# Spacing of the second batch's projection and split pieces among the lead-in score steps

A Trainium2 kernel in raw Bass, reviewed for correctness before it was run.

## The reference

~~~python
import numpy as np
import jax
import jax.numpy as jnp
def _softmax(x, axis=-1):
    return jax.nn.softmax(x, axis=axis)
def _gelu(x):
    return jax.nn.gelu(x, approximate=True)
def _silu(x):
    return jax.nn.silu(x)
def _sigmoid(x):
    return jax.nn.sigmoid(x)
def _layernorm(x, axis=-1, eps=1e-05):
    m = jnp.mean(x, axis=axis, keepdims=True)
    v = jnp.var(x, axis=axis, keepdims=True)
    return (x - m) / jnp.sqrt(v + eps)
def _scatter_add(tgt, idx, src, axis=0):
    return tgt.at[idx].add(src)
def _segment_sum(src, seg, n):
    return jax.ops.segment_sum(src, seg, n)
kernel_name = 'mk_sandwich_d1_jaxref_r8_fcfe86'
def setup_inputs(seed: int=0):
    np.random.seed(seed)
    _w = jnp.asarray
    def _L0_attn_setup():
        import jax, jax.numpy as jnp
        import numpy as np
        B, S, IN_DIM, D_MODEL, NUM_HEADS = (4, 256, 128, 128, 16)
        HEAD_DIM = D_MODEL // NUM_HEADS
        CAUSAL = True
        NEG = -9000000000000000.0
        def _xavier(key, shape):
            fan_out, fan_in = shape
            limit = (6.0 / (fan_in + fan_out)) ** 0.5
            return jax.random.uniform(key, shape, jnp.float32, -limit, limit)
        key = jax.random.key(seed)
        ks = jax.random.split(key, 5)
        x = jax.random.normal(ks[0], (B, S, IN_DIM), jnp.float32)
        Wq = _xavier(ks[1], (D_MODEL, IN_DIM))
        Wk = _xavier(ks[2], (D_MODEL, IN_DIM))
        Wv = _xavier(ks[3], (D_MODEL, IN_DIM))
        Wo = _xavier(ks[4], (D_MODEL, D_MODEL))
        bq = jnp.zeros((D_MODEL,), jnp.float32)
        bk = jnp.zeros((D_MODEL,), jnp.float32)
        bv = jnp.zeros((D_MODEL,), jnp.float32)
        bo = jnp.zeros((D_MODEL,), jnp.float32)
        return {'x': x, 'Wq': Wq, 'bq': bq, 'Wk': Wk, 'bk': bk, 'Wv': Wv, 'bv': bv, 'Wo': Wo, 'bo': bo}
    _L0_attn_in = _L0_attn_setup()
    def _L0_ffn_setup():
        import jax, jax.numpy as jnp
        import numpy as np
        B, N, C, H, REG = (1, 2309, 128, 16, 5)
        D = C // H
        key = jax.random.key(seed)
        k0, k1, k2, k3 = jax.random.split(key, 4)
        x = jax.random.normal(k0, (B, N, C), dtype=jnp.float32)
        g_info = jax.random.normal(k1, (12, 2, C), dtype=jnp.float32)
        W_qkv = jax.random.normal(k2, (C, 3 * C), dtype=jnp.float32) * 0.02
        W_proj = jax.random.normal(k3, (C, C), dtype=jnp.float32) * 0.02
        b_proj = jnp.zeros((C,), dtype=jnp.float32)
        return {'x': x, 'g_info': g_info, 'W_qkv': W_qkv, 'W_proj': W_proj, 'b_proj': b_proj}
    _L0_ffn_in = _L0_ffn_setup()
    _d = {'L0_attn_x': _L0_attn_in['x'], 'L0_attn_Wq': _L0_attn_in['Wq'], 'L0_attn_bq': _L0_attn_in['bq'], 'L0_attn_Wk': _L0_attn_in['Wk'], 'L0_attn_bk': _L0_attn_in['bk'], 'L0_attn_Wv': _L0_attn_in['Wv'], 'L0_attn_bv': _L0_attn_in['bv'], 'L0_attn_Wo': _L0_attn_in['Wo'], 'L0_attn_bo': _L0_attn_in['bo'], 'L0_ffn_g_info': _L0_ffn_in['g_info'], 'L0_ffn_W_qkv': _L0_ffn_in['W_qkv'], 'L0_ffn_W_proj': _L0_ffn_in['W_proj'], 'L0_ffn_b_proj': _L0_ffn_in['b_proj']}
    _x0 = _d['L0_attn_x']
    _d['L0_attn_x'] = jax.random.normal(jax.random.fold_in(jax.random.key(seed), 1), (8, 512, 128), dtype=_x0.dtype)
    del _x0
    return _d
def reference(L0_attn_x, L0_attn_Wq, L0_attn_bq, L0_attn_Wk, L0_attn_bk, L0_attn_Wv, L0_attn_bv, L0_attn_Wo, L0_attn_bo, L0_ffn_g_info, L0_ffn_W_qkv, L0_ffn_W_proj, L0_ffn_b_proj):
    def _L0_attn_ref(x, Wq, bq, Wk, bk, Wv, bv, Wo, bo):
        import jax, jax.numpy as jnp
        import numpy as np
        B, S, IN_DIM, D_MODEL, NUM_HEADS = (4, 256, 128, 128, 16)
        HEAD_DIM = D_MODEL // NUM_HEADS
        CAUSAL = True
        NEG = -9000000000000000.0
        def _xavier(key, shape):
            fan_out, fan_in = shape
            limit = (6.0 / (fan_in + fan_out)) ** 0.5
            return jax.random.uniform(key, shape, jnp.float32, -limit, limit)
        batch, seq, _ = x.shape
        q = x @ Wq.T + bq
        k = x @ Wk.T + bk
        v = x @ Wv.T + bv
        def split(t):
            return t.reshape(batch, seq, NUM_HEADS, HEAD_DIM).transpose(0, 2, 1, 3)
        q, k, v = (split(q), split(k), split(v))
        scores = jnp.einsum('bhqd,bhkd->bhqk', q, k) / jnp.sqrt(jnp.float32(HEAD_DIM))
        if CAUSAL:
            mask = jnp.tril(jnp.ones((seq, seq), bool))
            scores = jnp.where(mask, scores, jnp.float32(NEG))
        attn = jax.nn.softmax(scores, axis=-1)
        out = jnp.einsum('bhqk,bhkd->bhqd', attn, v)
        out = out.transpose(0, 2, 1, 3).reshape(batch, seq, D_MODEL)
        return out @ Wo.T + bo
    def _L0_ffn_ref(x, g_info, W_qkv, W_proj, b_proj):
        import jax, jax.numpy as jnp
        import numpy as np
        B, N, C, H, REG = (1, 2309, 128, 16, 5)
        D = C // H
        Bx, Nx, Cx = x.shape
        scale = D ** (-0.5)
        qkv = (x @ W_qkv).reshape(Bx, Nx, 3, H, D)
        q, k, v = (qkv[:, :, 0], qkv[:, :, 1], qkv[:, :, 2])
        g_layer = g_info[0].reshape(-1, H, D)
        q_g = g_layer[0]
        q_pure = q[:, REG:]
        q_n = q_pure / jnp.linalg.norm(q_pure, axis=-1, keepdims=True)
        qg_n = q_g / jnp.linalg.norm(q_g, axis=-1, keepdims=True)
        sim = (qg_n[None, None] * q_n).sum(-1).mean(-1)
        sim = (sim - sim.min()) / (sim.max() - sim.min())
        pos = sim > 0.9
        logits = jnp.einsum('bqhd,bkhd->bhqk', q * scale, k)
        def masked_attn(tok_mask):
            key_mask = jnp.concatenate([jnp.ones((Bx, REG), bool), tok_mask], axis=1)
            l = jnp.where(key_mask[:, None, None, :], logits, -jnp.inf)
            a = jax.nn.softmax(l, axis=-1)
            return jnp.einsum('bhqk,bkhd->bqhd', a, v)
        x_pos = masked_attn(pos)
        x_neg = masked_attn(~pos)
        reg_out = (x_pos[:, :REG] + x_neg[:, :REG]) * 0.5
        tok_out = jnp.where(pos[:, :, None, None], x_pos[:, REG:], x_neg[:, REG:])
        out = jnp.concatenate([reg_out, tok_out], axis=1).reshape(Bx, Nx, Cx)
        return out @ W_proj + b_proj
    x = L0_attn_x
    x = x + _layernorm(_L0_attn_ref(_layernorm(x, axis=-1), L0_attn_Wq, L0_attn_bq, L0_attn_Wk, L0_attn_bk, L0_attn_Wv, L0_attn_bv, L0_attn_Wo, L0_attn_bo), axis=-1)
    x = x + _layernorm(_L0_ffn_ref(_layernorm(x, axis=-1), L0_ffn_g_info, L0_ffn_W_qkv, L0_ffn_W_proj, L0_ffn_b_proj), axis=-1)
    return x
_drawn_inputs = setup_inputs
def setup_inputs(seed=0):
    import zlib
    import numpy as np
    out = dict(_drawn_inputs(seed))
    spreads = {'L0_attn_bq': (0.0, 0.1),
     'L0_attn_bk': (0.0, 0.1),
     'L0_attn_bv': (0.0, 0.1),
     'L0_attn_bo': (0.0, 0.1),
     'L0_ffn_b_proj': (0.0, 0.1)}
    factors = {}
    for name, (base, spread) in spreads.items():
        noise = np.random.default_rng([zlib.crc32(name.encode()), seed]).standard_normal(out[name].shape)
        drawn = base * np.exp(spread * noise) if base else spread * noise
        out[name] = jnp.asarray(drawn.astype(out[name].dtype))
    for name, factor in factors.items():
        out[name] = (out[name] * factor).astype(out[name].dtype)
    return out
~~~

## The kernel before

This version passed the check below.

Parts that the change does not touch are left out, as marked.

~~~python
from contextlib import ExitStack
import concourse.bass as bass
from concourse import mybir
F32 = mybir.dt.float32
BF16 = mybir.dt.bfloat16
U32 = mybir.dt.uint32
I32 = mybir.dt.int32
ALU = mybir.AluOpType
ACT = mybir.ActivationFunctionType
AX = mybir.AxisListType
B, S, D, H, HD = 8, 512, 128, 16, 8
REG = 5
NB = S // 128
PAIRS, QUADS = H // 2, H // 4
TERMS = 6
MASK_ROW = 2 * TERMS * HD
MAX_ROW = MASK_ROW + 2
ROWS = MAX_ROW + 3
VW = 32
SCALE = 1.0 / float(HD) ** 0.5
BIG = 1.0e30
EPS = 1e-5
RSQRT_BITS = float(0x5f3759df)
XQ = H * REG
STEPS = 2 * QUADS
TURNS = B // 2
START = 16
TERMS_OF = (((0, 2), (1, 3, 4), (5,)), ((0, 3), (1, 2, 5), (4,)))
STORED_AT = (1, 0, 2)
class Steps:
    def __init__(self, eng, sem, base=0):
        self.eng, self.sem, self.base, self.n = eng, sem, base, 0
    def done(self, ins):
        ins.then_inc(self.sem, 1)
        self.n += 1
    def settle(self):
        self.eng.wait_ge(self.sem, self.base + self.n)
def score_uses(causal):
    if not causal:
        return [(i, [g], S) for i in range(NB) for g in range(4)]
    return ([(3, [g], 512) for g in range(4)] + [(2, [g], 384) for g in range(4)]
            + [(1, [0, 1], 256), (1, [2, 3], 256), (0, [0, 1, 2, 3], 128)])
def exp_uses(causal, kb):
    queries = S - 128 * kb if causal else S
    together = min(4, 512 // queries)
    return [(range(h, h + together), queries) for h in range(0, 4, together)]
SIM = ("sim_qg", "sim_qq", "sim_sums", "sim_root0", "sim_root1", "sim_root2")
def prepared(stats, norm, q, two):
    pieces = [("xn_stats0", stats), ("xn_stats1", stats + 1), ("xn0", norm[0]), ("xn1", norm[1]), ("xT", q - 1), ("q", q),
              ("k", q + 1)] + [("qbd", q + 1)] * two + [("tok", q + 2)]
    pieces += [("split%d" % n, q + 1 + n) for n in range(6)]
    return pieces + ([("sx", q + 3)] + [(k, q + 3 + n) for n, k in enumerate(SIM)]) * two
def posted(first):
    return [("reg", first), ("oT", first + 1), ("y", first + 2), ("y_stats0", first + 2), ("y_stats1", first + 3),
            ("x_new0", first + 5), ("x_new1", first + 6)]
SLOTS = 4 * STEPS
PREP1_EVEN = prepared(0, (3, 4), 6, False)
POST_ODD = posted(3)
PREP2_ODD = prepared(9, (12, 12), 14, True)
PREP1_ODD = prepared(13, (16, 17), 22, False)
POST_EVEN = posted(19)
PREP2_EVEN = prepared(25, (28, 28), 30, True)
NEG_EVEN = [("n_add", 9), ("n_max", 10), ("n_exp", 11), ("n_eT", 12), ("n_o", 13), ("n_sum", 14)]
NEG_ODD = [("n_add", 25), ("n_max", 26), ("n_exp", 27), ("n_eT", 28), ("n_o", 29), ("n_sum", 30)]
SPLITS = [("split%d" % n) for n in (0, 3, 1, 4, 2, 5)]
LAST_ORDER = [(0, "tok"), (1, "reg"), (1, "oT")] + [(0, "split%d" % n) for n in range(6)] + [
    (0, "sx"), (1, "y"), (1, "y_stats0"), (1, "y_stats1"), (1, "x_new0"), (1, "x_new1"), (1, "xn_stats0"), (1, "xn_stats1"),
    (0, "sim_qg"), (0, "sim_qq"), (1, "xn0"), (1, "xn1"), (1, "xT")] + [(0, k) for k in SIM[2:]] + [
    (1, "tok"), (1, "q"), (1, "k"), (1, "sim_qg"), (1, "sim_qq")] + [(1, k) for k in SPLITS] + [
    (1, k) for k in SIM[2:]] + [(1, "qbd"), (1, "sx")]
SIGNALS = ("st_ready exp_done tri_done s_ready max_done split split_step mT_psum mT_ready max_row0 max_row1 "
           "pv_done pv_read oT_psum rec_done o_done qk_load0 qk_load1 qk_late0 qk_late1 v_ready0 v_ready1 "
           "dve_step pow_done xn_ready xT_psum xT_ready qk_psum qk_read tok_psum tok_read part_done0 part_done1 stored0 stored1 "
           "qbd_ready sx_psum sx_read sim_pool sim_dve post_psum post_read y_psum y_read x_done reg_step out_done "
           "n_step n_exp n_eT_psum n_eT_read n_o_psum n_o_read n_sum_psum n_sum_read").split()
RINGS = {"work": 4, "st": 3}
BANK_READ = {"ST": "exp_done", "S": "max_done", "mT": "mT_ready", "OT": "o_done", "xT": "xT_ready", "q": "qk_read", "k": "qk_read", "tok": "tok_read",
             "sx": "sx_read", "oT": "post_read", "y": "y_read", "n_eT": "n_eT_read", "n_o": "n_o_read",
             "n_sum": "n_sum_read"}
MAXIMA_AT = {False: [range(4 * kb, 4 * kb + 4) for kb in range(NB)],
             True: [range(0, 3), range(3, 6), range(6, 8), range(8, 11)]}
class Step:
    def __init__(self, kind, m=0, kb=0, batch=0, two=False, use=0):
        self.kind, self.m, self.kb, self.batch, self.two, self.use = kind, m, kb, batch, two, use
def work_of(pieces, batch, two, slot=None):
    return [Step(k, batch=batch, two=two) for k, at in pieces if slot is None or at == slot]
def turn_steps(causal, first, last):
    steps = []
    load_at = {0: 1, 16: 2}
    if causal and first:
        load_at = {2: 1, 16: 2}
    for m in range(STEPS):
        for kb in range(NB):
            slot = 4 * m + kb
            load = [Step(k, batch=load_at[slot]) for k in ("load", "lay")
                    ] if slot in load_at and not (last and load_at[slot] == 2) else []
            steps += load[0:1]
            others = [Step("ST", m, kb, use=n) for n in range(len(exp_uses(causal, kb)))]
            if slot > 0 or not first:
                others.append(Step("PV", (slot - 1) // 4, (kb - 1) % 4))
            maxima = [] if last and m + 2 >= STEPS else [Step("S", m + 2, use=n) for n in MAXIMA_AT[causal][kb]]
            placed = [(n / len(maxima), 0, n) for n in range(len(maxima))] + [((n + 0.5) / len(others), 1, n)
                                                                             for n in range(len(others))]
            steps += [(maxima, others)[which][n] for _, which, n in sorted(placed)]
            steps += load[1:2]
            if kb == 1 and not (last and m + 1 == STEPS):
                steps.append(Step("mT", m + 1))
            if kb == 2 and (m > 0 or not first):
                steps.append(Step("OT", m - 1))
            if causal and not first:
                steps += work_of(PREP2_EVEN, -2, True, slot + SLOTS)
            if causal and not last:
                steps += work_of(PREP1_EVEN, 2, False, slot)
            if not first:
                steps += work_of(POST_ODD, -1, True, slot) + (work_of(PREP2_ODD, -1, True, slot) if causal else [])
            if causal and not last:
                steps += work_of(PREP1_ODD, 3, False, slot)
            if not causal:
                steps += work_of(NEG_EVEN, 0, True, slot) + work_of(NEG_ODD, 1, True, slot)
            steps += work_of(POST_EVEN, 0, True, slot) + (work_of(PREP2_EVEN, 0, True, slot) if causal else [])
    return steps
def ahead_steps(causal):
    steps = []
    if causal:
        steps = [Step(k) for k, _ in PREP1_EVEN if k not in SPLITS] + [Step(k) for k in SPLITS]
    steps += [Step("load", batch=0), Step("lay", batch=0)]
    steps += work_of([(k, at) for k, at in PREP1_ODD if at < 22], 1, False) if causal else []
    between = work_of([(k, at) for k, at in PREP1_ODD if at >= 22], 1, False) if causal else []
    n_uses = len(score_uses(causal))
    for n in range(2 * n_uses):
        steps.append(Step("S", n // n_uses, use=n % n_uses))
        steps += between[n - 6:n - 5] if n >= 6 else []
        if n == n_uses + 3:
            steps.append(Step("mT", 0))
    return steps
def after_steps(causal):
    steps = [Step("PV", -1, NB - 1), Step("OT", -1)]
    if not causal:
        return steps + work_of(POST_ODD, 1, True)
    left = [k for k, at in PREP2_EVEN if at >= SLOTS]
    return steps + [Step(k, batch=b, two=True) for b, k in LAST_ORDER if b or k in left]
def counts(step, causal):
    k, two = step.kind, step.two
    if k == "ST":
        return {"st_ready": 1, "exp_done": 1, "tri_done": int(causal and step.use == len(exp_uses(causal, step.kb)) - 1)}
    if k == "S":
        over = int(step.use == len(score_uses(causal)) - 1)
        return {"s_ready": 1, "max_done": 1, "split": over, "split_step": 4 * over}
    if k == "PV":
        return {"pv_done": 1, "pv_read": int(step.kb == 3)}
    if k == "mT":
        return {"mT_psum": 1, "mT_ready": 1, "max_row%d" % (step.m % 2): 16}
    if k.startswith("split"):
        n = int(k[5:])
        return {"part_done%d" % (n // 3): 1, "stored%d" % (n // 3): 16 * len(TERMS_OF[n // 3][STORED_AT[n % 3]])}
    return {
        "OT": {"oT_psum": 1, "rec_done": 1, "o_done": 1},
        "load": {"qk_load%d" % (step.batch % 2): 16 * (3 if causal else 5),
                 "qk_late%d" % (step.batch % 2): 16 * (3 if causal else 4)},
        "lay": {"v_ready%d" % (step.batch % 2): 1},
        "xn_stats0": {"dve_step": NB},
        "xn_stats1": {"dve_step": NB + 1, "pow_done": 1},
        "xn0": {"xn_ready": NB // 2},
        "xn1": {"xn_ready": NB // 2},
        "xT": {"xT_psum": 1, "xT_ready": 1},
        "q": {"qk_psum": 1, "qk_read": 2},
        "k": {"qk_psum": 1, "qk_read": 2},
        "tok": {"tok_psum": 1 + two, "tok_read": 1 + two},
        "qbd": {"qbd_ready": 1},
        "sx": {"sx_psum": 1, "sx_read": 1},
        "sim_qg": {"sim_pool": 1},
        "sim_qq": {"sim_pool": 1},
        "sim_sums": {"sim_dve": 2},
        "sim_root0": {"sim_dve": 4},
        "sim_root1": {"sim_dve": 3},
        "sim_root2": {"sim_dve": 5},
        "n_add": {"n_step": 1},
        "n_max": {"n_step": 2},
        "n_exp": {"n_exp": 1},
        "n_eT": {"n_eT_psum": 1, "n_eT_read": 1, "n_step": 1},
        "n_o": {"n_o_psum": 1, "n_o_read": 1},
        "n_sum": {"n_sum_psum": 1, "n_sum_read": 1},
        "reg": {} if causal else {"reg_step": 2},
        "oT": {"post_psum": 1, "post_read": 1},
        "y": {"y_psum": 1, "y_read": 1},
        "y_stats0": {"dve_step": NB},
        "y_stats1": {"dve_step": NB + 1, "pow_done": 1},
        "x_new0": {"dve_step": NB // 2},
        "x_new1": {"dve_step": NB // 2, "x_done": 1, "out_done": 0 if causal else 16},
    }[k]
def banks_of(step, causal):
    k = step.kind
    return 1 + step.two if k == "tok" else int(k in BANK_READ)
class Part:
    def __init__(self, steps, causal, before, rings, tails=()):
        self.tails = tails
        self.steps, self.start, self.causal = steps, before, causal
        self.before, self.banks, self.by = [], [], {}
        local, rings = dict.fromkeys(SIGNALS, 0), dict(rings)
        for n, step in enumerate(steps):
            self.before.append(dict(local))
            for name, k in counts(step, causal).items():
                local[name] += k
            used = banks_of(step, causal)
            ring = "st" if step.kind == "ST" else "work"
            self.banks.append([(rings[ring] + b) % RINGS[ring] for b in range(used)])
            rings[ring] += used
            step.n = n
            self.by[step.kind, step.m, step.kb] = step
        self.total = local
        self.rings = rings
    def after(self):
        return {k: self.start[k] + self.total[k] for k in SIGNALS}
    def last_reads(self):
        reads = {}
        for step, banks in zip(self.steps, self.banks):
            for k, w in enumerate(banks):
                name = BANK_READ[step.kind]
                reads["st" if step.kind == "ST" else "work", w] = (name, self.total[name] - (self.before[step.n][name] + k + 1))
        return reads
    def at(self, turn, looped=0):
        self.turn, self.looped = turn, looped
        return self
    def upto(self, name, step):
        v = START + self.start[name] + self.before[step.n][name]
        if self.looped and self.total[name]:
            v = (self.turn - self.looped) * self.total[name] + v
        return v
    def through(self, name, step):
        return self.upto(name, step) + counts(step, self.causal).get(name, 0)
def build(nc, x, near, rows, tri, far, reg_tables, out):
    with ExitStack() as ctx:
        def sb(name, shape, dt=F32):
            return ctx.enter_context(nc.sbuf_tensor(name, shape, dt))
        def sem(name):
            return ctx.enter_context(nc.semaphore(name))
        def dram(name, shape, dt):
            return nc.dram_tensor(name, shape, dt).ap()
        x_all = sb("x_all", [128, B, NB, D])
        v_all = sb("v_all", [128, B, NB, D])
        o_turn = sb("o_turn", [128, 2, NB, D])
        qpad = sb("qpad", [128, 2, QUADS, 4, S], BF16)
        kk = sb("kk", [128, 2, PAIRS * S], BF16)
        vpad = sb("vpad", [128, 2, NB, H, VW])
        E = sb("E", [128, 4, 4, S])
        near_sb = sb("near_sb", [128, 4 * D + 2])
        wq_sb, wk_sb, wqv_sb, id32 = (near_sb[:, n * D:(n + 1) * D] for n in range(4))
        bq_sb, bk_sb = near_sb[:, 4 * D:4 * D + 1], near_sb[:, 4 * D + 1:4 * D + 2]
        rows_sb = sb("rows_sb", [128, 4, D])
        bv_bc, bo_bc, bp_bc, g_bc = (rows_sb[:, n, :] for n in range(4))
        far_sb = sb("far_sb", [128, 6 * D + H * REG])
        wo_sb, w2q_sb, w2k_sb = (far_sb[:, n * D:(n + 1) * D] for n in range(3))
        w2v_sb, wp_sb = far_sb[:, 3 * D:5 * D], far_sb[:, 5 * D:6 * D]
        bd_r = far_sb[:, 6 * D:].rearrange("p (h r) -> p h r", r=REG)
        reg_sb = sb("reg_sb", [XQ, D + REG])
        bd_c, selr_sb = reg_sb[:, 0:D], reg_sb[:, D:D + REG]
        id16 = sb("id16", [128, 128], BF16)
        tri_sb = sb("tri_sb", [128, 128], BF16)
        g_n = sb("g_n", [128, H])
        mhalf = sb("mhalf", [128, H])
        sim = sb("sim", [128, B, NB])
        sx_all = sb("sx_all", [XQ, B, S])
        o_neg = sb("o_neg", [REG, 2, D])
        xn = sb("xn", [128, NB, D])
        xT = sb("xT", [128, S])
        qf = sb("qf", [128, S])
        kf = sb("kf", [128, S])
        res = sb("res", [128, 2, S])
        parts = sb("parts", [128, 2, 3, S], BF16)
        stats = sb("stats", [128, NB, 6])
        mv = sb("mv", [128, NB, 2])
        rstd = sb("rstd", [128, NB])
        y_sb = sb("y_sb", [128, NB, D])
        oT2 = sb("oT2", [128, S])
        qtok = sb("qtok", [128, NB * D])
        prod = sb("prod", [128, 2, NB * D])
        dots = sb("dots", [128, NB * H])
        nrm2 = sb("nrm2", [128, NB * H])
        rs = sb("rs", [128, NB * H])
        rs2 = sb("rs2", [128, NB * H])
        qbd = sb("qbd", [128, H, REG])
        pen = sb("pen", [XQ, 2, S], BF16)
        ext = sb("ext", [XQ, S])
        xm = sb("xm", [XQ, 1])
        xsum = sb("xsum", [XQ, 1])
        eT = sb("eT", [128, NB * XQ])
        w80 = sb("w80", [XQ, D])
        nm = sb("nm", [128, 2, NB, 4])
        nmr = sb("nmr", [128, 2, NB, 4])
        nms = sb("nms", [128, 2, NB, 12], BF16)
        mT = sb("mT", [12, 2, S], BF16)
        oT = sb("oT", [128, 2, S])
        rec = sb("rec", [128, NB, 4])
        work = ctx.enter_context(nc.psum_tensor("work", [128, RINGS["work"], 512], F32))
        st = ctx.enter_context(nc.psum_tensor("st", [128, RINGS["st"], 512], F32))
        pv = ctx.enter_context(nc.psum_tensor("pv", [128, 512], F32))
        q_scr = {c: dram("q_scr%d" % c, [B, 2, TERMS, 64, S], BF16) for c in (True, False)}
        k_scr = {c: dram("k_scr%d" % c, [B, 2, TERMS, 64, S], BF16) for c in (True, False)}
        m_scr = dram("m_scr", [5, B, S], BF16)
        signal = {tag + name: sem(tag + name) for tag in ("p1_", "p2_") for name in SIGNALS}
        loaded, loaded_late = sem("loaded"), sem("loaded_late")
        held = sem("held")
        cleared, halves, v_zero, k_ones = sem("cleared"), sem("halves"), sem("v_zero"), sem("k_ones")
        g_step = sem("g_step")
        n_late = 1 + 1 + (B - 2)
        with nc.Block() as block:
            @block.sync
            def _(sp):
                def x_load(b):
                    return x_all[:, b, :, :], x[b].rearrange("(j p) d -> p j d", p=128)
                loads = [x_load(0), (near_sb[:], near), (rows_sb[:].rearrange("p a d -> p (a d)"),
                                                         rows.to_broadcast([128, 4 * D])), x_load(1), (tri_sb[:], tri)]
                for dst, src in loads:
                    sp.dma_start(dst, src).then_inc(loaded, 16)
                for dst, src in [(far_sb[:], far), (reg_sb[:], reg_tables)] + [x_load(b) for b in range(2, B)]:
                    sp.dma_start(dst, src).then_inc(loaded_late, 16)
                for name in SIGNALS:
                    sp.sem_inc(signal["p1_" + name], START)
                sp.wait_ge(loaded, 16 * len(loads))
            @block.scalar
            def _(act):
                for name in SIGNALS:
                    act.sem_inc(signal["p2_" + name], START)
            @block.vector
            def _(dve):
                nc.vector.memset(qpad[:], 0.0).then_inc(cleared, 1)
                dve.wait_ge(loaded, 16 * 5)
                nc.vector.tensor_copy(id16[:], id32).then_inc(cleared, 1)
            @block.gpsimd
            def _(pool):
                nc.gpsimd.memset(kk[MASK_ROW:ROWS].bitcast(U32), 0x3f803f80).then_inc(k_ones, 1)
                pool.wait_ge(k_ones, 1)
# ... lines 333 to 338 left out
        CSTEPS = 19
# ... lines 340 to 415 left out
        def phase(tag, causal):
            g = {name: signal[tag + name] for name in SIGNALS}
            n_uses = len(score_uses(causal))
            post_w, post_b = (wo_sb, bo_bc) if causal else (wp_sb, bp_bc)
            zero = dict.fromkeys(SIGNALS, 0)
            ahead = Part(ahead_steps(causal), causal, zero, dict.fromkeys(RINGS, 0))
# ... lines 422 to 426 left out
            after = Part(after_steps(causal), causal, last.after(), last.rings, [last])
            def go(eng, part_work, between=None):
                part_work(ahead.at(0))
                if causal:
                    eng.wait_ge(loaded_late, 16 * n_late)
                    if between:
                        between()
                part_work(first.at(0))
                with eng.Fori(1, TURNS - 1) as turn:
# ... lines 436 to 438 left out
            with nc.Block() as block:
                @block.tensor
                def _(pe):
                    def part_work(part):
# ... lines 443 to 447 left out
                        def take(step, k):
                            w = part.banks[step.n][k]
                            ring = "st" if step.kind == "ST" else "work"
                            for read in holder[ring, w]:
                                pe.wait_ge(*read)
                            name = BANK_READ[step.kind]
                            holder[ring, w] = [(g[name], up(name, step) + k + 1)]
                            return st[:, w, :] if ring == "st" else work[:, w, :]
                        for step in part.steps:
                            kind, m, kb = step.kind, step.m, step.kb
                            par, c = (m // 4) % 2, m % 4
                            wq_, wk_, wv_ = (w2q_sb, w2k_sb, w2v_sb) if step.two else (wq_sb, wk_sb, wqv_sb)
                            if kind == "S":
                                if step.use == 0 and c % 2 == 0:
                                    name = ("qk_load%d" if c == 0 else "qk_late%d") % par
                                    pe.wait_ge(g[name], up(name, step))
                                i, heads, keys = score_uses(causal)[step.use]
# ... lines 465 to 481 left out
                            elif kind == "ST":
                                if kb == 0 and step.use == 0:
                                    name = "max_row%d" % (m % 2)
                                    pe.wait_ge(g[name], up(name, step))
# ... lines 486 to 493 left out
                            elif kind == "PV":
                                made = part.by["ST", m, kb] if m >= 0 else None
                                if kb == 0:
                                    pe.wait_ge(g["pv_read"], up("pv_read", step))
# ... lines 498 to 500 left out
                                if causal:
                                    pe.wait_ge(g["tri_done"], thru("tri_done", made) if made
                                               else up("tri_done", part.steps[0]))
                                pe.wait_ge(g["exp_done"], thru("exp_done", made) if made else up("exp_done", part.steps[0]))
                                lo = kb * 128 if causal else 0
                                for h in range(4):
                                    mm = nc.tensor.matmul(pv[32 * h:32 * h + VW, lo:S], vpad[:, par, kb, 4 * c + h, :],
# ... lines 508 to 539 left out
                            elif kind in ("q", "k"):
                                bank = take(step, 0)
                                pe.wait_ge(g["xT_ready"], up("xT_ready", step))
                                nc.tensor.matmul(bank, (wq_ if kind == "q" else wk_)[:], xT[:], start=True, stop=True
                                                 ).then_inc(g["qk_psum"], 1)
                            elif kind == "tok":
# ... lines 546 to 584 left out
                def _(act):
                    def part_work(part):
                        up, thru = part.upto, part.through
                        for step in part.steps:
# ... lines 589 to 591 left out
                            if kind == "ST":
# ... lines 593 to 597 left out
                                nc.scalar.activation(E[:, kb, heads[0]:heads[-1] + 1, 0:queries],
                                                     src, ACT.Exp, scale=SCALE
                                                     ).then_inc(g["exp_done"], 1)
                            elif kind == "PV" and kb == 3:
                                act.wait_ge(g["pv_done"], thru("pv_done", step))
                                act.wait_ge(g["oT_psum"], up("oT_psum", step))
# ... lines 604 to 618 left out
                            elif kind in ("q", "k"):
                                s = 0 if kind == "q" else 1
                                dst, bias = ((qf, bq_sb), (kf, bk_sb))[s]
                                act.wait_ge(g["qk_psum"], thru("qk_psum", step))
# ... lines 623 to 625 left out
                                if step.two:
                                    ins = nc.scalar.copy(dst[:], work[:, banks[0], :])
                                else:
                                    ins = nc.scalar.activation(dst[:], work[:, banks[0], :], ACT.Identity, bias=bias[:])
                                ins.then_inc(g["qk_read"], 1)
# ... lines 631 to 633 left out
                            elif kind in ("split1", "split4"):
# ... lines 635 to 637 left out
                                nc.scalar.copy(parts[:, s, 0, :], res[:, s, :]).then_inc(g[name], 1)
                            elif kind == "tok" and step.two:
                                act.wait_ge(g["tok_psum"], up("tok_psum", step) + 1)
                                w3 = work[:, banks[0], :].rearrange("p (j d) -> p j d", d=D)
# ... lines 642 to 655 left out
                def _(dve):
# ... lines 657 to 667 left out
                    def part_work(part):
                        up, thru = part.upto, part.through
                        for step in part.steps:
# ... lines 671 to 720 left out
                            elif kind == "n_sum":
                                dve.wait_ge(g["reg_step"], up("reg_step", step))
                                dve.wait_ge(g["n_sum_psum"], thru("n_sum_psum", step))
                                nc.vector.tensor_copy(o_neg[:, step.batch % 2, :], work[0:REG, banks[0], 0:D]
                                                      ).then_inc(g["n_sum_read"], 1)
                            elif kind == "reg" and not causal:
                                o = o_turn[0:REG, step.batch % 2, 0, :]
                                dve.wait_ge(g["o_done"], up("o_done", step))
# ... lines 729 to 738 left out
                            elif kind.startswith(("y_stats", "xn_stats")):
# ... lines 740 to 744 left out
                                apart(dve)
                                statistics(steps, y_sb if kind[0] == "y" else x_all[:, batch, :, :], int(kind[-1]))
                            elif kind.startswith("x_new") and (causal or part is after):
                                steps = Steps(dve, g["dve_step"], up("dve_step", step))
                                steps.settle()
# ... lines 750 to 758 left out
                            elif kind in ("xn0", "xn1"):
# ... lines 760 to 762 left out
                                for j in range(half * NB // 2, (half + 1) * NB // 2):
                                    nc.vector.tensor_scalar(xn[:, j, :], x_all[:, batch, j, :], mv[:, j, 0:1], rstd[:, j:j + 1],
                                                            ALU.subtract, ALU.mult).then_inc(g["xn_ready"], 1)
                            elif kind == "tok" and not step.two:
                                dve.wait_ge(g["tok_psum"], thru("tok_psum", step))
                                w3 = work[:, banks[0], :].rearrange("p (j d) -> p j d", d=D)
                                nc.vector.tensor_tensor(v_all[:, batch, :, :], w3, bv_bc[:].unsqueeze(1).to_broadcast([128, NB, D]),
                                                        ALU.add).then_inc(g["tok_read"], 1)
                            elif kind == "qbd":
                                dve.wait_ge(g["qk_read"], up("qk_read", step))
                                dve.wait_ge(g["sx_psum"], up("sx_psum", step))
                                nc.vector.tensor_tensor(qbd[:], bd_r[:], qf[:, 0:REG].unsqueeze(1).to_broadcast([128, H, REG]),
                                                        ALU.mult).then_inc(g["qbd_ready"], 1)
                            elif kind == "sim_qq" and part is after and step.batch == 1:
                                dve.wait_ge(g["tok_read"], up("tok_read", step))
                                dve.wait_ge(g["sim_dve"], up("sim_dve", step))
# ... lines 779 to 814 left out
                def _(pool):
                    def raise_half(t, name):
                        nc.gpsimd.tensor_tensor(t[:], t[:], mhalf[:, 0:t.shape[1]], ALU.pow).then_inc(g[name], 1)
                    def part_work(part):
                        up, thru = part.upto, part.through
                        for step in part.steps:
                            kind, m, kb = step.kind, step.m, step.kb
                            batch = 2 * part.turn + step.batch
                            if kind == "ST" and counts(step, causal)["tri_done"]:
                                pool.wait_ge(g["exp_done"], thru("exp_done", step))
                                apart(pool)
                                diag = E[:, kb, :, 0:128]
                                nc.gpsimd.affine_select(out=diag, in_=diag, compare_op=ALU.is_ge, fill=0.0, base=0,
                                                        pattern=[[0, 4], [1, 128]], channel_multiplier=-1
                                                        ).then_inc(g["tri_done"], 1)
                            elif kind == "S" and counts(step, causal)["split"]:
                                steps = Steps(pool, g["split_step"], up("split_step", step))
                                pool.wait_ge(g["max_done"], thru("max_done", step))
# ... lines 833 to 856 left out
                            elif kind in ("y_stats1", "xn_stats1"):
                                pool.wait_ge(g["dve_step"], thru("dve_step", step))
                                raise_half(rstd, "pow_done")
                            elif kind.startswith("x_new") and not causal and part is not after:
                                steps = Steps(pool, g["dve_step"], up("dve_step", step))
                                steps.settle()
# ... lines 863 to 873 left out
                            elif kind in ("split0", "split2", "split3", "split5"):
# ... lines 875 to 879 left out
                                if n == 0:
                                    nc.gpsimd.tensor_tensor(res[:, k, :], src[:], parts[:, k, 1, :], ALU.subtract
                                                            ).then_inc(g[name], 1)
                                else:
                                    nc.gpsimd.tensor_tensor(parts[:, k, 2, :], res[:, k, :], parts[:, k, 0, :], ALU.subtract
                                                            ).then_inc(g[name], 1)
                            elif kind in ("sim_qg", "sim_qq"):
                                pool.wait_ge(g["tok_read"], up("tok_read", step))
                                pool.wait_ge(g["sim_dve"], up("sim_dve", step))
                                if kind == "sim_qg":
# ... lines 890 to 892 left out
                                    ins.then_inc(g["sim_pool"], 1)
                                elif not (part is after and step.batch == 1):
                                    nc.gpsimd.tensor_tensor(prod[:, 1, :], qtok[:], qtok[:], ALU.mult
                                                            ).then_inc(g["sim_pool"], 1)
# ... lines 897 to 911 left out
                def _(sp):
                    def part_work(part):
                        up, thru = part.upto, part.through
                        for step in part.steps:
                            kind, m = step.kind, step.m
                            batch = 2 * part.turn + step.batch
                            if kind == "load":
# ... lines 919 to 922 left out
                                if causal:
                                    for name in ("stored0", "stored1"):
                                        sp.wait_ge(g[name], up(name, step))
                                        apart(sp)
                                early = not causal and part is ahead
                                if not early:
                                    load_rows(sp, causal, batch, par, 0, there)
# ... lines 930 to 938 left out
                                if not early:
                                    load_rows(sp, causal, batch, par, 1, g["qk_late%d" % par])
                            elif kind == "OT" and causal and part is after:
                                sp.wait_ge(g["st_ready"], up("st_ready", step))
                                for name in ("stored0", "stored1"):
# ... lines 944 to 952 left out
                            elif kind.startswith("split"):
                                s, n = divmod(int(kind[5:]), 3)
                                p = STORED_AT[n]
                                if n == 0:
                                    sp.wait_ge(g["qk_read"], up("qk_read", step))
                                else:
                                    name = "part_done%d" % s
                                    sp.wait_ge(g[name], thru(name, step))
                                apart(sp)
                                for t in TERMS_OF[s][p]:
                                    sp.dma_start((q_scr, k_scr)[s][not step.two][batch, :, t, :, :], parts[:, s, p, :]
                                                 ).then_inc(g["stored%d" % s], 16)
                            elif kind == "x_new1" and not causal:
                                sp.wait_ge(g["x_done"], thru("x_done", step))
                                apart(sp)
# ... lines 968 to 977 left out
def kernel(**inputs):
# ... lines 979 to 989 left out
    arrays = {
# ... lines 991 to 998 left out
        "reg_tables": side([(cols[:, None] == np.repeat(np.arange(H), HD)[None, :]).astype(np.float32),
                            (np.tile(np.arange(REG), H)[:, None] == np.arange(REG)[None, :]).astype(np.float32)], axis=1),
# ... lines 1001 to 1003 left out
    aps = {k: nc.dram_tensor(k, v.shape, mybir.dt.from_np(v.dtype), kind="ExternalInput").ap() for k, v in arrays.items()}
    out = nc.dram_tensor("out", (B, S, D), F32, kind="ExternalOutput").ap()
# ... lines 1006 to 1009 left out
~~~

## The change

Before the first turn of the causal phase, `ahead_steps` finishes preparing batch 1 (q, k and tok projections, then the bf16 term splits and their stores to scratch) while the first score blocks of batch 0 run. The change spreads those pieces more thinly: one after every second score step from the ninth on, where before one followed every score step from the seventh on. The engines then alternate more evenly between score maxima and preparation, and the projections take `work` banks less densely. Semaphore thresholds and bank positions follow automatically, since `Part` counts them from the step list.

~~~diff
--- before.py
+++ after.py
@@ -128,9 +128,9 @@
     between = work_of([(k, at) for k, at in PREP1_ODD if at >= 22], 1, False) if causal else []
     n_uses = len(score_uses(causal))
     for n in range(2 * n_uses):
         steps.append(Step("S", n // n_uses, use=n % n_uses))
-        steps += between[n - 6:n - 5] if n >= 6 else []
+        steps += between[n // 2 - 4:n // 2 - 3] if n % 2 == 0 and n >= 8 else []
         if n == n_uses + 3:
             steps.append(Step("mT", 0))
     return steps
 def after_steps(causal):
~~~

## The check

The check is the build for the chip, then a run in the instruction-level simulator with its race detector on. The run must end, and the outputs must be finite and agree with the reference within bounds. The ways it can end:

A. it passes
B. a data race: two accesses to the same memory (SBUF, PSUM or DRAM) that nothing orders, a PSUM bank conflict among them
C. a semaphore race: a wait that different increments can meet, or an increment or clear that is not ordered with a wait and can change what the wait sees
D. deadlock or hang: instructions wait on each other for ever, whether the build finds the cycle, the simulator stops, or the run times out
E. NaN or inf turns up in an output or on the way
F. wrong values: finite, but they differ from the reference by more than the check allows
G. a read of memory that was never written or still holds another tile's data, or an access out of bounds
H. the build refuses the kernel: no space, an operand or instruction that the hardware rules do not allow, or a check of the builder such as low-precision accumulation
I. the chip stops the program with an error

## The review, before the run

**Which pieces are emitted (highest risk).** `PREP1_ODD = prepared(13, (16, 17), 22, False)` gives xn_stats0 at 13, xn_stats1 at 14, xn0 at 16, xn1 at 17, xT at 21, q at 22, k at 23, tok at 24 and split0 to split5 at 23 to 28. The filter `at >= 22` leaves nine pieces in `between`: q, k, tok, split0, split1, split2, split3, split4, split5.

In the causal phase `score_uses` has 4 + 4 + 2 + 1 = 11 entries, so `for n in range(2 * n_uses)` runs n = 0..21.
- The old slice used index n - 6 and placed all nine at n = 6..14.
- The new slice uses index n // 2 - 4 at even n >= 8. That gives q at 8, k at 10, tok at 12, split0 at 14, split1 at 16, split2 at 18 and split3 at 20.
- Index 7 would need n = 22 and index 8 would need n = 24. Neither exists.

So split4 and split5 of batch 1 are never emitted. Nothing after the loop appends the rest.

**What those two pieces store.** SP writes k scratch with `for t in TERMS_OF[s][p]`.
- split4 has s = 1, n = 1, p = 0: terms (0, 3).
- split5 has s = 1, n = 2, p = 2: term 4.
- split3 still stores terms (1, 2, 5).

`k_scr[True][1, :, t]` for t = 0, 3, 4 is therefore never written. No later step covers it: the turn parts use step batches 2 and 3 with `batch = 2 * part.turn + step.batch`, which reaches batches 2 to 7 only. The second phase uses the other `k_scr` entry.

**Who reads it.** The first turn has `load_at = {2: 1, 16: 2}`, so batch 1 is loaded at slot 2. `kk` holds 2 * TERMS * HD = 96 term rows per pair, so `load_rows` needs all six terms. The simulator's DRAM fill of NaN then reaches `kk`. S at m = 4 (issued when m = 2), and later ST, multiply those rows. The scores, the maxima and the exponentials of batch 1 become NaN.

**Does a wait catch it first?** No. `counts` is summed over the actual list. Before the load, `stored1` expects 16 + 96 + 48 = 160 instead of 208, and exactly 160 arrives. `part_done1` falls by two in both increments and waits. `first` starts from the shortened totals. There is no deadlock and no stale threshold in the visible lines, and the loop formula in `upto` uses the middle part's own totals.

**Bank rings.** q, k and tok are still emitted, so the ring positions after the lead-in are unchanged. `take` waits on the holder's read for each new order. Safe.

**Step order.** Every engine walks the same list, and waits refer to earlier steps or to the step's own producers. mT still follows n = 14. SP issues the max-row work before the stores of split1 to split3, which depend on earlier work only. Safe.

**Reuse of `parts`, `res` and `kf`.** The visible split waits are taken from cumulative counts, so batch 2 still follows split3 and its store. Dropping two readers adds no hazard. Some of the waits for reuse are in lines left out.

**v for batch 1.** tok is placed at n = 12, and `v_all` is complete before `lay` at slot 2. Safe.

**Non-causal phase.** `between` is empty there, so the new slice adds nothing.

**Build.** Shapes, operands and allocations do not change.

**Least trusted place:** `between[n // 2 - 4:n // 2 - 3] if n % 2 == 0 and n >= 8`. It has seven openings for nine pieces.

The root is a read of unwritten DRAM scratch. It should surface as a non-finite value on the way, since the fill is NaN. A direct refusal of the read is the main alternative, and finite wrong values would need a zero fill.

A 3%, B 3%, C 2%, D 3%, E 62%, F 5%, G 20%, H 1%, I 1%.

Forecast: E.

## The result

The version produced NaN or inf.

~~~text
NonfiniteError: k_scr1 has 98304 nan elements, 50%
~~~

## The repair

A later version passed the same check. Against the failing version:

~~~diff
--- before.py
+++ after.py
@@ -93,19 +93,19 @@
         for kb in range(NB):
             slot = 4 * m + kb
             load = [Step(k, batch=load_at[slot]) for k in ("load", "lay")
                     ] if slot in load_at and not (last and load_at[slot] == 2) else []
             steps += load[0:1]
             others = [Step("ST", m, kb, use=n) for n in range(len(exp_uses(causal, kb)))]
             if slot > 0 or not first:
                 others.append(Step("PV", (slot - 1) // 4, (kb - 1) % 4))
             maxima = [] if last and m + 2 >= STEPS else [Step("S", m + 2, use=n) for n in MAXIMA_AT[causal][kb]]
-            placed = [(n / len(maxima), 0, n) for n in range(len(maxima))] + [((n + 0.5) / len(others), 1, n)
+            placed = [(n / len(maxima), 0, n) for n in range(len(maxima))] + [((n + 0.7) / len(others), 1, n)
                                                                              for n in range(len(others))]
             steps += [(maxima, others)[which][n] for _, which, n in sorted(placed)]
             steps += load[1:2]
             if kb == 1 and not (last and m + 1 == STEPS):
                 steps.append(Step("mT", m + 1))
             if kb == 2 and (m > 0 or not first):
                 steps.append(Step("OT", m - 1))
             if causal and not first:
                 steps += work_of(PREP2_EVEN, -2, True, slot + SLOTS)
@@ -123,19 +123,19 @@
     steps = []
     if causal:
         steps = [Step(k) for k, _ in PREP1_EVEN if k not in SPLITS] + [Step(k) for k in SPLITS]
     steps += [Step("load", batch=0), Step("lay", batch=0)]
     steps += work_of([(k, at) for k, at in PREP1_ODD if at < 22], 1, False) if causal else []
     between = work_of([(k, at) for k, at in PREP1_ODD if at >= 22], 1, False) if causal else []
     n_uses = len(score_uses(causal))
     for n in range(2 * n_uses):
         steps.append(Step("S", n // n_uses, use=n % n_uses))
-        steps += between[n // 2 - 4:n // 2 - 3] if n % 2 == 0 and n >= 8 else []
+        steps += between[n // 2:n // 2 + 1] if n % 2 == 0 else []
         if n == n_uses + 3:
             steps.append(Step("mT", 0))
     return steps
 def after_steps(causal):
     steps = [Step("PV", -1, NB - 1), Step("OT", -1)]
     if not causal:
         return steps + work_of(POST_ODD, 1, True)
     left = [k for k, at in PREP2_EVEN if at >= SLOTS]
     return steps + [Step(k, batch=b, two=True) for b, k in LAST_ORDER if b or k in left]
~~~

## Which parts matter

Each of these was run through the same check:

- only the part of the repair at lines 102 to 102 (from `placed = [(n / len(maxima), 0, n) for n in range(len(maxima))] + [((n `) of the failing version: produced NaN or inf, as before
- only the part of the repair at lines 132 to 132 (from `steps += between[n // 2 - 4:n // 2 - 3] if n % 2 == 0 and n >= 8 else `) of the failing version: passed the check

## Why

The fault is in the one changed line of `ahead_steps`: `steps += between[n // 2 - 4:n // 2 - 3] if n % 2 == 0 and n >= 8 else []`. It has too few openings for the list it is meant to empty.

`PREP1_ODD = prepared(13, (16, 17), 22, False)`, filtered by `at >= 22`, leaves nine pieces in `between`: q, k, tok and split0 to split5. In the causal phase `score_uses` has 4 + 4 + 2 + 1 = 11 entries, so the loop runs n = 0 to 21. The changed line takes index n // 2 - 4 at n = 8, 10, 12, 14, 16, 18 and 20, which is indices 0 to 6. Indices 7 and 8 would need n = 22 and n = 24. The old line took index n - 6 from n = 6 and used all nine by n = 14. The changed loop ends before its slice reaches the end of the list, and nothing appends the remainder. So split4 and split5 of batch 1 never become steps.

SP's store loop, `for t in TERMS_OF[s][p]`, shows what is lost. With `STORED_AT = (1, 0, 2)`, split3 stores k terms 1, 2 and 5, split4 stores 0 and 3, and split5 stores 4. So terms 0, 3 and 4 of batch 1 are never written. Split0 to split2 store all six q terms, so the q scratch is complete.

This matches the message. `"k_scr%d" % c` with c = `True` is `k_scr1`, the causal phase's scratch, of shape `[B, 2, TERMS, 64, S]`. One index of the dimension of size 2 holds 6 * 64 * 512 = 196608 elements per batch. Three missing terms are 3 * 64 * 512 = 98304, which is 50%. The first turn loads batch 1 at slot 2 (`load_at = {2: 1, 16: 2}`), and a load that reads one such half would report exactly this count.

No wait stops it. `Part` sums `counts` over the steps that exist. Before that load `stored1` is expected at 16 + 96 + 48 = 160 rather than 208, and 160 is what arrives. Increments and thresholds shrink together, so the omission leaves no semaphore trace.

The repair's line is `steps += between[n // 2:n // 2 + 1] if n % 2 == 0 else []`. It takes indices 0 to 8 at n = 0, 2, ..., 16, so all nine pieces are emitted within 22 trips, still one per two score steps. Alone it passed the check. It restores the missing stores, so it is a cure and does not hide the NaN.

The change from `(n + 0.5)` to `(n + 0.7)` in `placed` only shifts how score maxima interleave with the other steps of a turn. Alone it still produced NaN or inf, and the other part passed without it, so it is not part of the cure.

The evidence does not settle which of the two `load_rows` calls reported first, since the body of `load_rows` is left out.

## On a chip

Yes: the stores are absent from the program, so on a chip the load would bring whatever bytes that DRAM scratch held into the k rows of batch 1, and that batch's causal scores, with everything computed from them, would be wrong or non-finite, unless those bytes happened to be right, with no wait to flag it. This rests on the code; it was not run on a chip, and nothing shown says what such DRAM holds.

## The review in hindsight

The review was right, and the deciding step was enumerating the slice against the loop bound: "Index 7 would need n = 22 and index 8 would need n = 24. Neither exists." It then carried the two missing names through `TERMS_OF` and `STORED_AT` to terms 0, 3 and 4. Three terms of six is the 50% in the message.

The wait arithmetic, 160 instead of 208, showed that the load's own wait on `stored1` would not hang.

One detail ran later than the tool did. The review followed the NaN into `kk`, the scores and the exponentials, while the tool named `k_scr1` itself. Working out 3 * 64 * 512 from the shape `[B, 2, TERMS, 64, S]` would have given the size of the gap in each half that a load could read. The chosen letter was the correct one, with a refused read kept as the alternative.

## What to carry to other kernels

When work items are dealt out through a slice inside a loop of fixed length, list the indices that the first and last trips reach and compare them with the length of the list, because items that no trip reaches are dropped silently. Thinning the rate from one per trip to one per two trips stretches nine items over 17 trips instead of nine, so check that this many trips remain after the start. Where semaphore thresholds are summed from the same step list, a missing producer lowers the waits as well, so check separately that every scratch region a load reads has a store.
